# A change to a kernel

A Trainium2 kernel in Tile for eight cores. Each change is traced through the code before it is run; then its result is given, and at the end why.

## The inputs

From the reference program:

~~~python
kernel_name = 'mk_seq_postln_d1_jaxref_r4_e1f632'
~~~

The reference program's inputs, by name, type and shape, before any split over the cores:

~~~text
L0_attn_X: bfloat16 [8, 1024, 256]
L0_attn_W_Q: bfloat16 [256, 256]
L0_attn_W_K: bfloat16 [256, 256]
L0_attn_W_V: bfloat16 [256, 256]
L0_ffn_w_gate: bfloat16 [704, 256]
L0_ffn_w_up: bfloat16 [704, 256]
L0_ffn_w_down: bfloat16 [256, 704]
~~~

## The kernel

This version passes the check below.

~~~python
import math
import numpy as np
import concourse.bass as bass
from concourse import mybir
from concourse.libnrt import get_dma_mask_from_physical, logical_to_physical_core_id
A = mybir.AluOpType
F = mybir.ActivationFunctionType
X = mybir.AxisListType.X
BF = mybir.dt.bfloat16
F16 = mybir.dt.float16
F32 = mybir.dt.float32
U16 = mybir.dt.uint16
P = 128
L = 1024
H = 256
I = 704
NT = L // P
NB_X = H // 16
NB_H = I // 16
WCOLS = 544
def input_shard_spec():
    return {"L0_attn_X": (("core_a", "core_b", "hbm"), None, None)}
def _tables():
    import ml_dtypes
    bf = ml_dtypes.bfloat16
    half = H // 2
    scale_vec = (np.arange(0, H, 2, dtype=np.float32) + 0.4 * H) / (1.4 * H)
    power = np.arange(L, dtype=np.float32) / 512.0
    scale = scale_vec[:, None].astype(np.float64) ** power[None, :]
    inv_freq = (1.0 / 10000.0 ** (np.arange(half, dtype=np.float32) / half)).astype(np.float32)
    ang = (np.arange(L, dtype=np.float32)[None, :] * inv_freq[:, None]).astype(np.float32).astype(np.float64)
    s, c = np.sin(ang), np.cos(ang)
    rope = np.stack([c * scale, s * scale, c / scale, s / scale], axis=1)
    p = np.arange(P)[:, None]
    x = np.arange(15 * P)[None, :]
    d = np.abs(p - x + 7 * P)
    decay = 0.9 ** d.astype(np.float64)
    decay[decay < 1.2e-38] = 0.0
    return rope.astype(bf), decay.astype(bf), np.eye(P).astype(bf)
def kernel(tc, ins, outs):
    nc = tc.nc
    V, S, G, T = nc.vector, nc.scalar, nc.gpsimd, nc.tensor
    out = outs[0]
    groups = [list(range(8))]
    rope_np, decay_np, eye_np = _tables()
    rope_d = nc.inline_tensor(rope_np, name="rope_tab")
    decay_d = nc.inline_tensor(decay_np, name="decay_tab")
    eye_d = nc.inline_tensor(eye_np, name="eye_tab")
    from contextlib import ExitStack
    with ExitStack() as es:
        con = es.enter_context(tc.sbuf_pool(name="con", bufs=1))
        wk = es.enter_context(tc.sbuf_pool(name="wk", bufs=3))
        y4 = es.enter_context(tc.sbuf_pool(name="y4", bufs=4))
        sm = es.enter_context(tc.sbuf_pool(name="sm", bufs=5))
        pS = es.enter_context(tc.psum_pool(name="pS", bufs=2))
        pT = es.enter_context(tc.psum_pool(name="pT", bufs=2))
        pO = es.enter_context(tc.psum_pool(name="pO", bufs=2))
        es.enter_context(tc.manual_schedule())
        ident = con.tile([P, P], BF, name="ident")
        x_sb = con.tile([P, NT, H], BF, name="x_sb")
        wqkv = con.tile([P, 3, 2, H], BF, name="wqkv")
        rope = con.tile([P, 4, L], BF, name="rope")
        decay = con.tile([P, 15 * P], BF, name="decay")
        wgu = con.tile([88, 2, H], BF, name="wgu")
        wd = con.tile([32, I], BF, name="wd")
        mhalf = con.tile([P, 1], F32, name="mhalf")
        wmine = con.tile([P, WCOLS], BF, name="wmine")
        wall = con.tile([P, 8, WCOLS], BF, name="wall")
        hqs = [con.tile([P, 6, P], BF, name="hq%d" % k) for k in range(3)]
        evs = [con.tile([P, 8, H], BF, name="ev%d" % i) for i in range(NT)]
        xin = ins["L0_attn_X"]
        wsrc = [ins[k][:, :].rearrange("(c p) f -> p c f", p=P) for k in ("L0_attn_W_Q", "L0_attn_W_K", "L0_attn_W_V")]
        S.dma_start(out=ident[:], in_=eye_d[:, :])
        for t in range(0, NT, 4):
            nc.sync.dma_start(out=x_sb[:, t:t + 4, :], in_=xin[0, t * P:(t + 4) * P, :].rearrange("(t p) f -> p t f", p=P))
        nc.sync.dma_start(out=wqkv[:, 1], in_=wsrc[1])
        nc.sync.dma_start(out=rope[:, 2:4], in_=rope_d[:, 2:4, :])
        nc.sync.dma_start(out=wqkv[:, 0], in_=wsrc[0])
        nc.sync.dma_start(out=rope[:, 0:2], in_=rope_d[:, 0:2, :])
        nc.sync.dma_start(out=wqkv[:, 2], in_=wsrc[2])
        nc.sync.dma_start(out=decay[:], in_=decay_d[:, :])
        pid = G.partition_id()
        for n, k in enumerate(("L0_ffn_w_gate", "L0_ffn_w_up")):
            src = ins[k][:, :].rearrange("(b j) f -> j b f", j=16)
            G.dma_start(out=wgu[:, n, :], in_=src[bass.ds(pid * 2, 2)])
        src = ins["L0_ffn_w_down"][:, :].rearrange("(b j) f -> j b f", j=16)
        G.dma_start(out=wd[:], in_=src[bass.ds(pid * 2, 2)])
        warm = con.tile([P, 512], BF, name="warm")
        V.memset(warm[:], 0.0)
        G.memset(mhalf[:], -0.5)
        eps = con.tile([P, 1], F32, name="eps")
        G.memset(eps[:], 1e-5)
        G.memset(wmine[:, 352:], 0.0)
        G.memset(wmine[64:, :352], 0.0)
        for k in range(3):
            G.memset(hqs[k][:, 5, 64:], 0.0)
        def scales(m, n, np_, tag):
            sp = sm.tile([np_, n], BF, name="sp_" + tag)
            iv = sm.tile([np_, n], BF, name="iv_" + tag)
            V.tensor_scalar(sp[:], m, 16384.0 / 6.0, 16384.0e-12, A.mult, A.max)
            with nc.allow_low_precision(reason="block scale kept in bf16"):
                V.reciprocal(iv[:], sp[:])
            return sp, iv
        MAGIC = 1.5 * 2.0 ** 32
        def rnd(q):
            u = q.bitcast(U16)
            V.tensor_scalar(u, u, MAGIC, MAGIC, A.add, A.subtract)
        xT = con.tile([P, 2, L], BF, name="xT")
        wps0 = pS.tile([P, L], F32, name="S")
        for k in range(6):
            T.matmul(wps0[:, :512], lhsT=warm[:, :P], rhs=warm[:], start=True, stop=True)
        for h in range(4):
            ps = pO.tile([P, 2, 2, P], BF, name="O") if h % 2 else pT.tile([P, 2, 2, P], BF, name="T")
            for t in range(2):
                for c in range(2):
                    T.transpose(ps[:, c, t], x_sb[:, h * 2 + t, c * P:(c + 1) * P], ident[:])
            (V.tensor_copy if h % 2 else S.copy)(xT[:, :, h * 256:(h + 1) * 256].rearrange("p c (t q) -> p c t q", t=2), ps[:])
        raw, rot, tt = {}, {}, {}
        for nm in "qk":
            raw[nm] = con.tile([P, 2, L], BF, name=nm + "raw")
            rot[nm] = con.tile([P, 2, L], BF, name=nm + "rot")
            tt[nm] = [con.tile([P, 2, L], BF, name=nm + "t%d" % k) for k in range(2)]
        for n, nm in ((1, "k"), (0, "q")):
            for h in range(2):
                ps = pS.tile([P, 2, 512], F32, name="S")
                for eo in range(2):
                    for c in range(2):
                        T.matmul(ps[:, eo], lhsT=wqkv[:, n, c, eo::2], rhs=xT[:, c, h * 512:(h + 1) * 512],
                                 start=c == 0, stop=c == 1)
                S.copy(raw[nm][:, :, h * 512:(h + 1) * 512], ps[:])
        v_sb = con.tile([P, NT, H], BF, name="v_sb")
        for h in range(2):
            ps = pS.tile([P, 4, H], F32, name="S")
            for t in range(4):
                for c in range(2):
                    T.matmul(ps[:, t], lhsT=xT[:, c, (h * 4 + t) * P:(h * 4 + t + 1) * P], rhs=wqkv[:, 2, c],
                             start=c == 0, stop=c == 1)
            S.copy(v_sb[:, h * 4:(h + 1) * 4], ps[:])
        wm = sm.tile([88, 2 * NB_X], F32, name="wm")
        dm = sm.tile([32, NB_H], F32, name="dm")
        wq16 = con.tile([88, 2, H], F16, name="wq16")
        wqb = con.tile([88, 2, H], BF, name="wqb")
        wd16 = con.tile([32, I], F16, name="wd16")
        wdb = con.tile([32, I], BF, name="wdb")
        D = {}
        def gq1():
            V.tensor_reduce(wm[:], wgu[:].rearrange("p g (b j) -> p (g b) j", j=16), X, A.max, apply_absolute_value=True)
        def gq2():
            D["w"] = scales(wm[:], 2 * NB_X, 88, "w")
        def gq3():
            for g in range(2):
                V.tensor_tensor(wq16[:, g].rearrange("p (j b) -> p j b", j=16),
                                wgu[:, g].rearrange("p (b j) -> p j b", j=16),
                                D["w"][1][:, g * 16:(g + 1) * 16].unsqueeze(1).broadcast_to([88, 16, 16]), A.mult)
        def gq4():
            rnd(wq16[:].rearrange("p g f -> p (g f)"))
            for g in range(2):
                G.tensor_tensor(wqb[:, g].rearrange("p (j b) -> p j b", j=16),
                                wq16[:, g].rearrange("p (j b) -> p j b", j=16),
                                D["w"][0][:, g * 16:(g + 1) * 16].unsqueeze(1).broadcast_to([88, 16, 16]), A.mult)
        def dq1():
            V.tensor_reduce(dm[:], wd[:].rearrange("p (b j) -> p b j", j=16), X, A.max, apply_absolute_value=True)
        def dq2():
            D["s"] = scales(dm[:], NB_H, 32, "d")
        def dq3():
            div = D["s"][1]
            V.tensor_tensor(wd16[:].rearrange("p (j b) -> p j b", j=16), wd[:].rearrange("p (b j) -> p j b", j=16),
                            div[:].unsqueeze(1).broadcast_to([32, 16, NB_H]), A.mult)
        def dq4():
            rnd(wd16[:])
            dsp = D["s"][0]
            G.tensor_tensor(wdb[:].rearrange("p (j b) -> p j b", j=16), wd16[:].rearrange("p (j b) -> p j b", j=16),
                            dsp[:].unsqueeze(1).broadcast_to([32, 16, NB_H]), A.mult)
        def rope_part(E, nm, n, lo, hi):
            w = hi - lo
            co = rope[:, 2 * n, lo:hi].unsqueeze(1).broadcast_to([P, 2, w])
            si = rope[:, 2 * n + 1, lo:hi].unsqueeze(1).broadcast_to([P, 2, w])
            rw, t0, t1 = raw[nm][:, :, lo:hi], tt[nm][0], tt[nm][1]
            E.tensor_tensor(t0[:, :, lo:hi], rw, co, A.mult)
            E.tensor_tensor(t1[:, :, lo:hi], rw, si, A.mult)
            E.tensor_tensor(rot[nm][:, 0, lo:hi], t0[:, 0, lo:hi], t1[:, 1, lo:hi], A.subtract)
            E.tensor_tensor(rot[nm][:, 1, lo:hi], t0[:, 1, lo:hi], t1[:, 0, lo:hi], A.add)
        def rope_ops(nm, n, lo, hi):
            w = hi - lo
            co = rope[:, 2 * n, lo:hi].unsqueeze(1).broadcast_to([P, 2, w])
            si = rope[:, 2 * n + 1, lo:hi].unsqueeze(1).broadcast_to([P, 2, w])
            rw, t0, t1 = raw[nm][:, :, lo:hi], tt[nm][0], tt[nm][1]
            return [lambda E: E.tensor_tensor(t0[:, :, lo:hi], rw, co, A.mult),
                    lambda E: E.tensor_tensor(t1[:, :, lo:hi], rw, si, A.mult),
                    lambda E: E.tensor_tensor(rot[nm][:, 0, lo:hi], t0[:, 0, lo:hi], t1[:, 1, lo:hi], A.subtract),
                    lambda E: E.tensor_tensor(rot[nm][:, 1, lo:hi], t0[:, 1, lo:hi], t1[:, 0, lo:hi], A.add)]
        k0, k1, q0 = rope_ops("k", 1, 0, 512), rope_ops("k", 1, 512, L), rope_ops("q", 0, 0, 256)
        k0[0](V)
        k0[1](V)
        k1[1](G)
        k0[2](V)
        k0[3](V)
        k1[0](V)
        q0[0](V)
        q0[1](V)
        k1[2](V)
        k1[3](V)
        q0[2](V)
        q0[3](V)
        rope_part(V, "q", 0, 256, 512)
        rope_part(G, "q", 0, 512, L)
        qr, kr = rot["q"], rot["k"]
        def weights_out():
            wps = pT.tile([P, 1024], BF, name="T")
            for g in range(2):
                for c in range(2):
                    o = (g * 2 + c) * 88
                    T.transpose(wps[:, o:o + 88], wqb[:, g, c * P:(c + 1) * P], ident[:88, :88])
            for c in range(6):
                n = min(P, I - c * P)
                T.transpose(wps[:n, 352 + c * 32:384 + c * 32], wdb[:, c * P:c * P + n], ident[:32, :32])
            S.copy(wmine[:, :512], wps[:, :512])
            S.copy(wmine[:64, 512:], wps[:64, 512:544])
            with tc.collective(replica_groups=groups, shared_outs=[wall[:]], sems=1) as cc:
                inc = cc.remote_dma_broadcast_einops(wall[:], wmine[:], remote_sem=cc.sems[0], repeat="R p f -> S p R f")
                cc.wait_inc(cc.sems[0], inc, acquire=[wall[:]])
        x1 = con.tile([P, NT, H], BF, name="x1")
        x1qT = con.tile([P, NT, 2, P], BF, name="x1qT")
        R = [dict() for _ in range(NT)]
        def a_S(i):
            sps = R[i]["s"] = pS.tile([P, L], F32, name="S")
            for h in range(2):
                for c in range(2):
                    T.matmul(sps[:, h * 512:(h + 1) * 512], lhsT=qr[:, c, i * P:(i + 1) * P],
                             rhs=kr[:, c, h * 512:(h + 1) * 512], start=c == 0, stop=c == 1)
        def a_max(i):
            nm = R[i]["nm"] = sm.tile([P, 1], F32, name="nm")
            V.tensor_reduce(nm[:], R[i]["s"][:], X, A.max, negate=True)
        def a_exp(i):
            pr = R[i]["pr"] = wk.tile([P, L], BF, name="pr")
            ls = R[i]["ls"] = sm.tile([P, 1], F32, name="ls")
            S.activation(pr[:], R[i]["s"][:], F.Exp, bias=R[i]["nm"][:], accum_out=ls[:])
        def a_T(i):
            tp = R[i]["tp"] = pT.tile([P, 1024], BF, name="T")
            for j in range(NT):
                T.transpose(tp[:, j * P:(j + 1) * P], R[i]["pr"][:, j * P:(j + 1) * P], ident[:])
        def a_decay(i):
            pt = R[i]["pt"] = wk.tile([P, L], BF, name="pt")
            V.tensor_tensor(pt[:], R[i]["tp"][:], decay[:, (7 - i) * P:(15 - i) * P], A.mult)
            ri = R[i]["ri"] = sm.tile([P, 1], F32, name="ri")
            V.reciprocal(ri[:], R[i]["ls"][:])
        def a_PV(i):
            op = R[i]["op"] = pO.tile([P, H], F32, name="O")
            pt = R[i]["pt"]
            for j in range(NT):
                T.matmul(op[:], lhsT=pt[:, j * P:(j + 1) * P], rhs=v_sb[:, j], start=j == 0, stop=j == NT - 1)
        def a_y(i):
            y = R[i]["y"] = y4.tile([P, H], BF, name="y")
            R[i]["ys"] = sm.tile([P, 1], F32, name="ys")
            V.scalar_tensor_tensor(y[:], R[i]["op"][:], R[i]["ri"][:], x_sb[:, i], A.mult, A.add,
                                   accum_out=R[i]["ys"][:])
        def st_bn(i, src):
            st = R[i]["st"] = sm.tile([P, 6], F32, name="st")
            V.bn_stats(st[:], src)
        def st_ag(i):
            mv = R[i]["mv"] = sm.tile([P, 2], F32, name="mv")
            V.bn_aggr(mv[:], R[i]["st"][:])
        def st_pow(i):
            mv = R[i]["mv"]
            ve = sm.tile([P, 1], F32, name="ve")
            rs = R[i]["rs"] = sm.tile([P, 1], F32, name="rs")
            G.tensor_scalar(ve[:], mv[:, 1:2], 1e-5, None, A.add)
            G.tensor_tensor(rs[:], ve[:], mhalf[:], A.pow)
            b = R[i]["nb"] = sm.tile([P, 1], F32, name="nb")
            G.tensor_scalar(b[:], mv[:, 0:1], -1.0, rs[:], A.mult, A.mult)
        def a_nm(i):
            b = R[i]["nmean"] = sm.tile([P, 1], F32, name="nmean")
            G.tensor_scalar(b[:], R[i]["ys"][:], -1.0 / H, None, A.mult)
        def a_sq(i):
            R[i]["ssq"] = sm.tile([P, 1], F32, name="ssq")
            sqj = wk.tile([P, H], BF, name="sqj")
            S.activation(sqj[:], R[i]["y"][:], F.Square, bias=R[i]["nmean"][:], accum_out=R[i]["ssq"][:])
        def a_pow(i):
            ve = sm.tile([P, 1], F32, name="ve")
            rs = R[i]["rs"] = sm.tile([P, 1], F32, name="rs")
            G.tensor_scalar(ve[:], R[i]["ssq"][:], 1.0 / H, 1e-5, A.mult, A.add)
            G.tensor_tensor(rs[:], ve[:], mhalf[:], A.pow)
            b = R[i]["nb"] = sm.tile([P, 1], F32, name="nb")
            G.tensor_tensor(b[:], R[i]["nmean"][:], rs[:], A.mult)
        def a_x1(i):
            S.activation(x1[:, i].rearrange("p (j b) -> p b j", j=16), R[i]["y"][:].rearrange("p (b j) -> p b j", j=16),
                         F.Identity, bias=R[i]["nb"][:], scale=R[i]["rs"][:])
        def a_am(i):
            m = R[i]["m"] = sm.tile([P, NB_X], F32, name="m")
            V.tensor_reduce(m[:], x1[:, i].rearrange("p (j b) -> p b j", j=16), X, A.max, apply_absolute_value=True)
        def a_sc(i):
            R[i]["sp"], R[i]["iv"] = scales(R[i]["m"][:], NB_X, P, "x")
        def a_q(i):
            q16 = R[i]["q16"] = wk.tile([P, H], F16, name="q16")
            G.tensor_tensor(q16[:].rearrange("p (j b) -> p j b", j=16), x1[:, i].rearrange("p (j b) -> p j b", j=16),
                            R[i]["iv"][:].unsqueeze(1).broadcast_to([P, 16, NB_X]), A.mult)
        def a_qb(i):
            qb = R[i]["qb"] = wk.tile([P, H], BF, name="qb")
            G.tensor_tensor(qb[:].rearrange("p (j b) -> p j b", j=16), R[i]["q16"][:].rearrange("p (j b) -> p j b", j=16),
                            R[i]["sp"][:].unsqueeze(1).broadcast_to([P, 16, NB_X]), A.mult)
        def a_xT(i):
            tp = R[i]["xtp"] = pT.tile([P, 1024], BF, name="T")
            for c in range(2):
                T.transpose(tp[:, c * P:(c + 1) * P], R[i]["qb"][:, c * P:(c + 1) * P], ident[:])
        def a_ev(i):
            S.copy(x1qT[:, i].rearrange("p c q -> p (c q)"), R[i]["xtp"][:, :H])
        def f_gu(i, hf):
            ps = R[i]["gu%d" % hf] = pS.tile([P, 2, 512], F32, name="S")
            for g in range(2):
                for c in range(2):
                    o = (g * 2 + c) * 88
                    T.matmul(ps[:, g, :352], lhsT=x1qT[:, i, c], rhs=wall[:, hf * 4:(hf + 1) * 4, o:o + 88],
                             start=c == 0, stop=c == 1)
        def f_act(i, hf):
            if hf == 0:
                R[i]["sg"] = wk.tile([P, 2, 352], BF, name="sg")
                R[i]["up"] = wk.tile([P, 2, 352], BF, name="up")
            ps = R[i]["gu%d" % hf]
            S.activation(R[i]["sg"][:, hf], ps[:, 0, :352], F.Silu)
            S.copy(R[i]["up"][:, hf], ps[:, 1, :352])
        def f_mul(i, hf):
            if hf == 0:
                R[i]["hb"] = wk.tile([P, 2, 352], BF, name="hb")
            V.tensor_tensor(R[i]["hb"][:, hf], R[i]["sg"][:, hf], R[i]["up"][:, hf], A.mult)
        def hflat(i):
            return R[i]["hb"][:].rearrange("p a b -> p (a b)").rearrange("p (j b) -> p j b", j=16)
        def f_am(i):
            m = R[i]["mh"] = sm.tile([P, NB_H], F32, name="mh")
            V.tensor_reduce(m[:], hflat(i).rearrange("p j b -> p b j"), X, A.max, apply_absolute_value=True)
        def f_sp(i):
            sp = R[i]["sph"] = sm.tile([P, NB_H], BF, name="sp_h")
            V.tensor_scalar(sp[:], R[i]["mh"][:], 16384.0 / 6.0, 16384.0e-12, A.mult, A.max)
        def f_iv(i):
            iv = R[i]["ivh"] = sm.tile([P, NB_H], BF, name="iv_h")
            with nc.allow_low_precision(reason="block scale kept in bf16"):
                V.reciprocal(iv[:], R[i]["sph"][:])
        def f_xn(i):
            h16 = R[i]["h16"] = wk.tile([P, I], F16, name="h16")
            V.tensor_tensor(h16[:].rearrange("p (j b) -> p j b", j=16), hflat(i),
                            R[i]["ivh"][:].unsqueeze(1).broadcast_to([P, 16, NB_H]), A.mult)
        def f_hq(i):
            hq = hqs[i % 3][:].rearrange("p c q -> p (c q)")[:, :I]
            (V if i == NT - 1 else G).tensor_tensor(hq.rearrange("p (j b) -> p j b", j=16), R[i]["h16"][:].rearrange("p (j b) -> p j b", j=16),
                            R[i]["sph"][:].unsqueeze(1).broadcast_to([P, 16, NB_H]), A.mult)
        def f_T(i):
            tp = R[i]["htp"] = pT.tile([P, 1024], BF, name="T")
            for c in range(6):
                T.transpose(tp[:, c * P:(c + 1) * P], hqs[i % 3][:, c], ident[:])
        def f_ev(i):
            hT = R[i]["hT"] = wk.tile([P, 6, P], BF, name="hT")
            S.copy(hT[:].rearrange("p c q -> p (c q)"), R[i]["htp"][:, :768])
        def f_dn(i):
            zp = R[i]["z"] = pO.tile([P, H], F32, name="O")
            T.matmul(zp[:], lhsT=ident[:], rhs=x1[:, i], start=True, stop=False)
            for c in range(6):
                T.matmul(zp[:], lhsT=R[i]["hT"][:, c], rhs=wall[:, :, 352 + c * 32:384 + c * 32], start=False, stop=c == 5)
        def f_out(i):
            ot = R[i]["ot"] = wk.tile([P, H], BF, name="ot")
            S.activation(ot[:].rearrange("p (b j) -> p j b", j=16), R[i]["z"][:].rearrange("p (j b) -> p j b", j=16),
                         F.Identity, bias=R[i]["nb"][:], scale=R[i]["rs"][:])
        def late_rs(i):
            sd = sm.tile([P, 1], F32, name="sd")
            S.activation(sd[:], R[i]["mv"][:, 1:2], F.Sqrt, bias=eps[:])
            rs = R[i]["rs"] = sm.tile([P, 1], F32, name="rs")
            V.reciprocal(rs[:], sd[:])
        def late_out(i):
            ot = R[i]["ot"] = wk.tile([P, H], BF, name="ot")
            V.tensor_scalar(ot[:].rearrange("p (b j) -> p j b", j=16), R[i]["z"][:].rearrange("p (j b) -> p j b", j=16),
                            R[i]["mv"][:, 0:1], R[i]["rs"][:], A.subtract, A.mult)
        col = {}
        LATE = 5
        def f_send(i):
            cc = col["cc"]
            inc = cc.remote_dma_broadcast_einops(evs[i][:], R[i]["ot"][:], remote_sem=cc.sems[i], repeat="R p f -> S p R f")
            cc.wait_inc(cc.sems[i], inc, acquire=[evs[i][:]])
            nc.sync.dma_start(out=out[:, i * P:(i + 1) * P, :].rearrange("r p f -> p r f"), in_=evs[i][:])
        def late_sends():
            cc = col["cc"]
            for arm in tc.SwitchCoreId([mybir.EngineType.Pool, mybir.EngineType.SP], n=128):
                r = arm.logical % 8
                root = logical_to_physical_core_id(arm.logical - r, 0)
                masks = [get_dma_mask_from_physical(logical_to_physical_core_id(arm.logical - r + k, 0), root) for k in range(8)]
                for i in range(LATE, NT):
                    ot = R[i]["ot"]
                    rows = slice(i * P, (i + 1) * P)
                    if r == 0:
                        if i == LATE:
                            cc.wait_entry_barrier(synchronizes=[])
                        nc.sync.dma_start(out=out[0, rows, :], in_=ot[:])
                        cc.wait_inc(cc.sems[i], sum(bin(m).count("1") for m in masks[1:]), acquire=[evs[i][:]])
                        nc.sync.dma_start(out=out[1:8, rows, :].rearrange("r p f -> p r f"), in_=evs[i][:, 1:8])
                    else:
                        cc.remote_dma(evs[i][:, r], ot[:], remote_sem=cc.sems[i], pid=root % 8, routing_id=arm.pa.rid,
                                      dma_engine_mask=masks[r])
        def at(f, i, *a):
            if 0 <= i < NT:
                f(i, *a)
        def a_r(i):
            rnd(R[i]["q16"][:])
        def f_r(i):
            rnd(R[i]["h16"][:])
        def bn_b(i):
            st_bn(i, R[i]["z"][:])
        FO = 7
        a_S(0)
        a_S(1)
        a_max(0)
        a_exp(0)
        for g in range(NT + FO + 6):
            f = g - FO
            if g == 4:
                weights_out()
            if g == 5:
                col["cc"] = es.enter_context(tc.collective(replica_groups=groups, shared_outs=[e[:] for e in evs], sems=NT))
            at(a_T, g)
            at(a_xT, g - 4)
            at(f_gu, f, 0)
            at(f_gu, f, 1)
            at(a_S, g + 2)
            at(a_x1, g - 2)
            at(a_max, g + 1)
            at(a_exp, g + 1)
            at(a_y, g - 1)
            at(a_nm, g - 1)
            at(a_sq, g - 1)
            at(a_ev, g - 4)
            at(a_r, g - 3)
            at(a_qb, g - 3)
            at(a_decay, g)
            at(a_PV, g)
            at(a_am, g - 2)
            if g == 0:
                gq1()
                gq2()
            if g == 1:
                gq3()
                gq4()
            if g == 2:
                dq1()
                dq2()
            if g == 3:
                dq3()
                dq4()
            at(a_sc, g - 2)
            at(a_pow, g - 1)
            at(a_q, g - 2)
            at(f_hq, f - 2)
            at(f_dn, f - 3)
            at(f_T, f - 2)
            at(f_am, f - 1)
            at(bn_b, f - 4)
            at(f_sp, f - 1)
            if f - 4 >= 0:
                at(st_ag, f - 4)
                at(late_rs if f - 4 >= LATE else st_pow, f - 4)
                if f - 4 >= LATE:
                    at(late_out, f - 4)
            at(f_iv, f - 1)
            at(f_act, f, 0)
            at(f_act, f, 1)
            at(f_mul, f, 0)
            at(f_xn, f - 1)
            at(f_mul, f, 1)
            at(f_r, f - 1)
            at(f_ev, f - 2)
            if f - 4 < LATE:
                at(f_out, f - 4)
                at(f_send, f - 4)
        late_sends()
~~~

## The check

Each version is built for the chip and then run in the instruction-level simulator with its race detector on. The run must end, and the outputs must be finite and agree with the reference within bounds. A version can fail by a data race, a semaphore race, a deadlock, NaN or inf, wrong values, a read of memory that it has not written, or a refusal by the build. The simulator fills memory that was never written with NaN and refuses most reads of bytes that still belong to an earlier tile. Tile gives a tile its slot at its first write; tiles of one tag take their slots in the order in which the code first writes them, while other ready work may be reordered; a deadlock over slots is found when the kernel is built. The race detector takes semaphore waits and drains, with what follows from them, as order. Queue order serves between TensorE's matmuls and transposes, except in the row-tile case below; on another engine it does not order a compute instruction's write after an earlier compute instruction's read, whatever the distance. It also counts as data races, when nothing orders them, two engines on one PSUM bank and 32-partition quadrant, reads included; two matmuls from different row tiles of one tiling mode into one bank and quadrant; and two Pool instructions in which different Q7 cores both read or both write the same 16 partitions, the cores being counted from each operand's start partition. A wait on an engine's compute instruction covers its earlier compute instructions. Most reads of SBUF or PSUM bytes last written under another tensor's name are refused, padding included.

## Change 1, to the kernel above

~~~diff
--- before.py
+++ after.py
@@ -70,7 +70,7 @@
         evs = [con.tile([P, 8, H], BF, name="ev%d" % i) for i in range(NT)]
         xin = ins["L0_attn_X"]
         wsrc = [ins[k][:, :].rearrange("(c p) f -> p c f", p=P) for k in ("L0_attn_W_Q", "L0_attn_W_K", "L0_attn_W_V")]
-        S.dma_start(out=ident[:], in_=eye_d[:, :])
+        G.dma_start(out=ident[:], in_=eye_d[:, :])
         for t in range(0, NT, 4):
             nc.sync.dma_start(out=x_sb[:, t:t + 4, :], in_=xin[0, t * P:(t + 4) * P, :].rearrange("(t p) f -> p t f", p=P))
         nc.sync.dma_start(out=wqkv[:, 1], in_=wsrc[1])
@@ -79,12 +79,12 @@
         nc.sync.dma_start(out=rope[:, 0:2], in_=rope_d[:, 0:2, :])
         nc.sync.dma_start(out=wqkv[:, 2], in_=wsrc[2])
         nc.sync.dma_start(out=decay[:], in_=decay_d[:, :])
-        pid = G.partition_id()
+        pid = S.partition_id()
         for n, k in enumerate(("L0_ffn_w_gate", "L0_ffn_w_up")):
             src = ins[k][:, :].rearrange("(b j) f -> j b f", j=16)
-            G.dma_start(out=wgu[:, n, :], in_=src[bass.ds(pid * 2, 2)])
+            S.dma_start(out=wgu[:, n, :], in_=src[bass.ds(pid * 2, 2)])
         src = ins["L0_ffn_w_down"][:, :].rearrange("(b j) f -> j b f", j=16)
-        G.dma_start(out=wd[:], in_=src[bass.ds(pid * 2, 2)])
+        S.dma_start(out=wd[:], in_=src[bass.ds(pid * 2, 2)])
         warm = con.tile([P, 512], BF, name="warm")
         V.memset(warm[:], 0.0)
         G.memset(mhalf[:], -0.5)
@@ -109,12 +109,17 @@
         wps0 = pS.tile([P, L], F32, name="S")
         for k in range(6):
             T.matmul(wps0[:, :512], lhsT=warm[:, :P], rhs=warm[:], start=True, stop=True)
+        xps = []
         for h in range(4):
             ps = pO.tile([P, 2, 2, P], BF, name="O") if h % 2 else pT.tile([P, 2, 2, P], BF, name="T")
+            xps.append(ps)
             for t in range(2):
                 for c in range(2):
                     T.transpose(ps[:, c, t], x_sb[:, h * 2 + t, c * P:(c + 1) * P], ident[:])
-            (V.tensor_copy if h % 2 else S.copy)(xT[:, :, h * 256:(h + 1) * 256].rearrange("p c (t q) -> p c t q", t=2), ps[:])
+        def x_ev(h):
+            (V.tensor_copy if h % 2 else S.copy)(xT[:, :, h * 256:(h + 1) * 256].rearrange("p c (t q) -> p c t q", t=2), xps[h][:])
+        x_ev(0)
+        x_ev(2)
         raw, rot, tt = {}, {}, {}
         for nm in "qk":
             raw[nm] = con.tile([P, 2, L], BF, name=nm + "raw")
@@ -142,35 +147,39 @@
         wqb = con.tile([88, 2, H], BF, name="wqb")
         wd16 = con.tile([32, I], F16, name="wd16")
         wdb = con.tile([32, I], BF, name="wdb")
-        D = {}
-        def gq1():
-            V.tensor_reduce(wm[:], wgu[:].rearrange("p g (b j) -> p (g b) j", j=16), X, A.max, apply_absolute_value=True)
-        def gq2():
-            D["w"] = scales(wm[:], 2 * NB_X, 88, "w")
-        def gq3():
+        def wv(t, o=0):
+            return t.rearrange("p (j b) -> p j b", j=16)
+        def wscale(m, n, np_, tag):
+            return (sm.tile([np_, n], BF, name="sp_" + tag), sm.tile([np_, n], BF, name="iv_" + tag))
+        def sc_mul(sp, m):
+            V.tensor_scalar(sp[:], m[:], 16384.0 / 6.0, 16384.0e-12, A.mult, A.max)
+        def sc_inv(iv, sp):
+            with nc.allow_low_precision(reason="block scale kept in bf16"):
+                V.reciprocal(iv[:], sp[:])
+        def gbc(t, g):
+            return t[:, g * 16:(g + 1) * 16].unsqueeze(1).broadcast_to([88, 16, 16])
+        def dbc(t):
+            return t[:].unsqueeze(1).broadcast_to([32, 16, NB_H])
+        wsp, wiv = wscale(wm, 2 * NB_X, 88, "w")
+        dsp, div = wscale(dm, NB_H, 32, "d")
+        x_ev(1)
+        V.tensor_reduce(wm[:], wgu[:].rearrange("p g (b j) -> p (g b) j", j=16), X, A.max, apply_absolute_value=True)
+        x_ev(3)
+        sc_mul(wsp, wm)
+        V.tensor_reduce(dm[:], wd[:].rearrange("p (b j) -> p b j", j=16), X, A.max, apply_absolute_value=True)
+        sc_inv(wiv, wsp)
+        sc_mul(dsp, dm)
+        for g in range(2):
+            G.tensor_tensor(wv(wq16[:, g]), wgu[:, g].rearrange("p (b j) -> p j b", j=16), gbc(wiv, g), A.mult)
+        def wq_a():
+            sc_inv(div, dsp)
+            rnd(wq16[:].rearrange("p g f -> p (g f)"))
+            V.tensor_tensor(wv(wd16[:]), wd[:].rearrange("p (b j) -> p j b", j=16), dbc(div), A.mult)
+        def wq_b():
+            rnd(wd16[:])
             for g in range(2):
-                V.tensor_tensor(wq16[:, g].rearrange("p (j b) -> p j b", j=16),
-                                wgu[:, g].rearrange("p (b j) -> p j b", j=16),
-                                D["w"][1][:, g * 16:(g + 1) * 16].unsqueeze(1).broadcast_to([88, 16, 16]), A.mult)
-        def gq4():
-            rnd(wq16[:].rearrange("p g f -> p (g f)"))
-            for g in range(2):
-                G.tensor_tensor(wqb[:, g].rearrange("p (j b) -> p j b", j=16),
-                                wq16[:, g].rearrange("p (j b) -> p j b", j=16),
-                                D["w"][0][:, g * 16:(g + 1) * 16].unsqueeze(1).broadcast_to([88, 16, 16]), A.mult)
-        def dq1():
-            V.tensor_reduce(dm[:], wd[:].rearrange("p (b j) -> p b j", j=16), X, A.max, apply_absolute_value=True)
-        def dq2():
-            D["s"] = scales(dm[:], NB_H, 32, "d")
-        def dq3():
-            div = D["s"][1]
-            V.tensor_tensor(wd16[:].rearrange("p (j b) -> p j b", j=16), wd[:].rearrange("p (b j) -> p j b", j=16),
-                            div[:].unsqueeze(1).broadcast_to([32, 16, NB_H]), A.mult)
-        def dq4():
-            rnd(wd16[:])
-            dsp = D["s"][0]
-            G.tensor_tensor(wdb[:].rearrange("p (j b) -> p j b", j=16), wd16[:].rearrange("p (j b) -> p j b", j=16),
-                            dsp[:].unsqueeze(1).broadcast_to([32, 16, NB_H]), A.mult)
+                G.tensor_tensor(wv(wqb[:, g]), wv(wq16[:, g]), gbc(wsp, g), A.mult)
+            G.tensor_tensor(wv(wdb[:]), wv(wd16[:]), dbc(dsp), A.mult)
         def rope_part(E, nm, n, lo, hi):
             w = hi - lo
             co = rope[:, 2 * n, lo:hi].unsqueeze(1).broadcast_to([P, 2, w])
@@ -401,24 +410,24 @@
             rnd(R[i]["h16"][:])
         def bn_b(i):
             st_bn(i, R[i]["z"][:])
-        FO = 7
+        FO = 6
         a_S(0)
         a_S(1)
         a_max(0)
         a_exp(0)
         for g in range(NT + FO + 6):
             f = g - FO
-            if g == 4:
+            if g == 3:
                 weights_out()
             if g == 5:
                 col["cc"] = es.enter_context(tc.collective(replica_groups=groups, shared_outs=[e[:] for e in evs], sems=NT))
             at(a_T, g)
             at(a_xT, g - 4)
-            at(f_gu, f, 0)
-            at(f_gu, f, 1)
             at(a_S, g + 2)
             at(a_x1, g - 2)
             at(a_max, g + 1)
+            if g == 0:
+                wq_a()
             at(a_exp, g + 1)
             at(a_y, g - 1)
             at(a_nm, g - 1)
@@ -428,19 +437,11 @@
             at(a_qb, g - 3)
             at(a_decay, g)
             at(a_PV, g)
+            at(f_gu, f, 0)
+            at(f_gu, f, 1)
             at(a_am, g - 2)
             if g == 0:
-                gq1()
-                gq2()
-            if g == 1:
-                gq3()
-                gq4()
-            if g == 2:
-                dq1()
-                dq2()
-            if g == 3:
-                dq3()
-                dq4()
+                wq_b()
             at(a_sc, g - 2)
             at(a_pow, g - 1)
             at(a_q, g - 2)
@@ -465,5 +466,9 @@
             at(f_ev, f - 2)
             if f - 4 < LATE:
                 at(f_out, f - 4)
-                at(f_send, f - 4)
+            if f - 5 < LATE:
+                at(f_send, f - 5)
+            if f == NT:
+                dummy = sm.tile([P, 1], F32, name="sd")
+                S.activation(dummy[:], eps[:], F.Sqrt)
         late_sends()
~~~

### Trace

1. The hunks in order.
 - `ident` load moves from `S` to `G`.
 - `partition_id` and the `wgu`/`wd` loads move from `G` to `S`.
 - The four transposed x blocks (tags "T", "O" in `pT`, `pO`) are kept in `xps`. Their evacuation into `xT` becomes `x_ev(h)`: `x_ev(0)` and `x_ev(2)` are called at once, `x_ev(1)` and `x_ev(3)` in a later hunk.
 - Weight quantisation (`wm`, `dm`, `wq16`, `wqb`, `wd16`, `wdb`, tags sp_w, iv_w, sp_d, iv_d) leaves `gq1..dq4`. Part becomes straight code, part `wq_a` and `wq_b`, and the first multiply goes to `G`.
 - `FO` goes from 7 to 6, and `weights_out` moves from g=4 to g=3.
 - `f_gu` moves behind `a_PV`. `wq_a` and `wq_b` run at g=0.
 - `f_send` runs one trip later. A dummy `Sqrt` into a "sd" tile of `sm` is added at f=8.

2. Loads. `G.dma_start(out=ident[:], ...)` is a plain copy with equal dtypes, legal on the software path. `S.dma_start(out=wgu[:, n, :], in_=src[bass.ds(pid * 2, 2)])` is a plain copy with a run-time offset, and `pid` now comes from `S`, the same engine that issues it. Tile tracks the tiles written, so `T.transpose(..., ident[:])` waits on the new issuer. Nothing is lost here.

3. PSUM slots for `xps`. `pS` is 2 x [128, 1024] fp32 = 4 banks, `pT` 2 banks and `pO` 2 banks, so 8 in all. Each x block is 2*2*128 bf16 = 1 KiB, within one bank. h=0 takes T slot 0, h=1 O slot 0, h=2 T slot 1, h=3 O slot 1. Four live tiles fit four slots. Could holding blocks 1 and 3 longer starve a later tile? The next T tile is `a_T(0)` and the next O tile is `a_PV(0)`, both written after `x_ev(3)` in the code, so no slot cycle appears.

4. Who writes `xT`, and when in the code?
 - `x_ev(0)` writes columns 0:256, as `xT[:, :, h * 256:(h + 1) * 256]` with h=0.
 - `x_ev(2)` writes columns 512:768.
 - `x_ev(1)` would write 256:512 and `x_ev(3)` 768:1024. Both are called only after `wsp, wiv = wscale(...)` and `dsp, div = wscale(...)`.
 
 What stands between? The unchanged lines between the two hunks hold the whole projection loop: `for n, nm in ((1, "k"), (0, "q"))` with `T.matmul(ps[:, eo], lhsT=wqkv[:, n, c, eo::2], rhs=xT[:, c, h * 512:(h + 1) * 512], ...)`, and the `v_sb` loop with `lhsT=xT[:, c, (h * 4 + t) * P:...]`.

5. First trip by hand: n=1, h=0, eo=0, c=0. The moving operand is `xT[:, 0, 0:512]`. Columns 0:256 have a writer, `x_ev(0)`. Columns 256:512 have none so far in the code. At h=1 the operand is 512:1024, where 768:1024 has none. The v loop with h=0, t=2 reads 256:384, also unwritten. All k, q and v projections are affected.

6. Could the machine still run `x_ev(1)` first, since it sits on V and the matmul on T? Tile's edges come from the access history in the order the instructions are traced. When the matmul is traced, the only prior writes to `xT` are those of `x_ev(0)` and `x_ev(2)`, so of the writes to `xT` it can wait for those alone. When `x_ev(1)` is traced later, its write to 256:512 follows the matmuls' reads. It therefore gets a write-after-read edge and waits for the matmuls, on every schedule. The block is also under `tc.manual_schedule()`, so no reordering within an engine is asked for. Nothing can move the write before the read.

7. What lies in those bytes? `xT` is a `con` tile with bufs=1 and its own name. Its slot was given at `x_ev(0)`'s write, and no line before fills the remaining columns. `warm`, `wmine` and `hqs` are memset, but `xT` is not. So the matmul reads bytes that were never written; the simulator holds NaN there. Is it a race instead? The later write is ordered after the read by the write-after-read edge, so nothing unordered remains. Is it a hang? The matmuls do not wait for `x_ev(1)`, so there is no cycle.

8. Weight path. `V.tensor_reduce(wm[:], wgu...)` precedes `sc_mul(wsp, wm)`, then `sc_inv(wiv, wsp)`, then the `G` products into `wq16`. `wq_a` at g=0 writes `div` before `wd16` reads it through `dbc(div)`. `wq_b` rounds `wd16` and then makes `wqb` and `wdb`. `weights_out` at g=3 finds both written. `wsp` and `wiv` are [88, 32] and `gbc` cuts 16 columns for each g; `dsp` and `div` are [32, 44], matching `dbc`. The reciprocal stays inside `allow_low_precision`. The `G` operands are all SBUF. This part has its order right.

9. Main loop. With FO=6, `f_gu(0)` is at g=6 and `x1qT` tile 0 is written by `a_ev` at g=4. The last trip, g=19, has f=13, so `f_hq`, `f_dn` and the late stages cover i up to 7. `wall` comes from `weights_out` at g=3. `a_S(7)` is at g=5, before the first "S" use by `f_gu`, so that tag's order stays simple.

10. Sends. `f_send(f - 5)` first runs at f=5, g=11, after `col["cc"]` is set at g=5. It last runs for i=4 at f=9, the trip in which `late_out(5)` writes the next "ot". `wk` has 3 slots, enough for tiles 3, 4 and 5. The dummy "sd" tile is written at f=8 with `eps` already memset; `late_rs(5)` follows at f=9 and takes the next of 5 slots. No trouble there.

11. Weighing. The one fault is certain: the first K projection matmul reads `xT` columns 256:512 before any instruction writes them, and Tile's own edges fix that order. It is met near the start, before attention. The cause itself is the read of unwritten memory. The forecast is a failure on an unwritten read.

Verdict before the run: it reads memory that it has not written, or goes out of bounds (chance of passing: 4 in 100).

### Result

The version read memory that it had not written, or went out of bounds.

~~~text
concourse.bass_interp.WorkerFailure: Worker process crashed during simulation: 1 (exit code 1), 2 (exit code 1), 3 (exit code 1), 4 (exit code 1), 5 (exit code 1), 6 (exit code 1), 7 (exit code 1), 8 (exit code 1)
Worker 1 raised RuntimeError: Attempt to read data for sbuf tensor xT_162 (id: 29) accessed memory that's partially uninitialized
(The other workers' errors are in this exception's `raised`, and on stderr.)
~~~

## Trying a fix

Steps 4 to 7 found this fault. The message's tensor `xT_162` is their `xT`, partially uninitialized because blocks 1 and 3 are not evacuated before the projections read them. All eight workers, 1 to 8, stop. A repair must trace `x_ev(1)` and `x_ev(3)` before the projection matmuls that read their columns.

~~~diff
--- before.py
+++ after.py
@@ -119,6 +119,6 @@
         def x_ev(h):
             (V.tensor_copy if h % 2 else S.copy)(xT[:, :, h * 256:(h + 1) * 256].rearrange("p c (t q) -> p c t q", t=2), xps[h][:])
-        x_ev(0)
-        x_ev(2)
+        for h in range(4):
+            x_ev(h)
         raw, rot, tt = {}, {}, {}
         for nm in "qk":
@@ -163,7 +163,5 @@
         wsp, wiv = wscale(wm, 2 * NB_X, 88, "w")
         dsp, div = wscale(dm, NB_H, 32, "d")
-        x_ev(1)
         V.tensor_reduce(wm[:], wgu[:].rearrange("p g (b j) -> p (g b) j", j=16), X, A.max, apply_absolute_value=True)
-        x_ev(3)
         sc_mul(wsp, wm)
         V.tensor_reduce(dm[:], wd[:].rearrange("p (b j) -> p b j", j=16), X, A.max, apply_absolute_value=True)
~~~

All 1024 columns of `xT` are now written before any K, Q or V projection is traced, so each matmul waits for the copies it needs. The patch adds no tile and frees the "O" slots earlier in the code. The weight work stays ahead of the rope. What remains is a hidden fault in the never-reached part: `FO = 6`, the delayed `f_send`, or the dummy `Sqrt`. Their slot counts and write orders check out, so passing is likely. Chance of passing: 88 in 100.

The patched version passed the check.

The run confirms that writing all four blocks of `xT` first cures the fault, and that nothing behind it fails the check; it was not run on a chip. Given up is the placing of `x_ev(1)` and `x_ev(3)` around the `wm` reduction. Moving the projections behind `x_ev(3)` would keep it. "The weight work stays ahead of the rope" is false for `wq_a` and `wq_b`, traced at g=0 after it.

## Why change 1 failed

The deciding rule, write before read, is the checker's as stated; the order comes from the code. The passing kernel before the change was protected by evacuating each block inside the `for h in range(4)` loop, ahead of every projection. A chip (not run) would be harmed too: by the code's order K, Q and V are computed in part from leftover bytes of `xT`.

The trace in hindsight. Steps 4 to 7 decided it, and they hold. The result settles the doubts of steps 6 and 7: the outcome was neither a race nor a hang but a refused read. Step 10 pairs `f_send(4)` with `late_out(5)` at f=9, and that is right, since there f - 5 = 4 and f - 4 = 5. Step 1's "`f_send` runs one trip later" holds when counted in f, from the trip of its `f_out`; counted in g, its calls stay at 11 to 15, because `FO` fell by one. Step 6 rests in part on `tc.manual_schedule()`; the access-history argument beside it suffices. The patched version bears out steps 8 to 10, as far as the check goes: the weight path, main loop and sends passed as the change left them.

To carry over. When an evacuation loop is split into separately called pieces, list for each call the columns it writes and check that every reader standing before the last of the calls has all its columns written above it in the code.
